# A change to a kernel

A Trainium2 kernel in Tile for eight cores. Each change is traced through the code before it is run; then its result is given, and at the end why.

## The inputs

From the reference program:

~~~python
kernel_name = 'mk_decoder_postln_d1_seqx_r8_98181a'
~~~

The reference program's inputs, by name, type and shape, before any split over the cores:

~~~text
x: bfloat16 [16, 128, 128]
ctx_1024: bfloat16 [16, 128, 128]
L0_attn_Wq: bfloat16 [128, 128]
L0_attn_bq: bfloat16 [128]
L0_attn_Wk: bfloat16 [128, 128]
L0_attn_bk: bfloat16 [128]
L0_attn_Wv: bfloat16 [128, 128]
L0_attn_bv: bfloat16 [128]
L0_attn_Wo: bfloat16 [128, 128]
L0_attn_bo: bfloat16 [128]
L0_attn_rel_k: bfloat16 [41, 8]
L0_attn_rel_v: bfloat16 [41, 8]
L0_xattn_Wq: bfloat16 [128, 128]
L0_xattn_bq: bfloat16 [128]
L0_xattn_Wk: bfloat16 [128, 128]
L0_xattn_bk: bfloat16 [128]
L0_xattn_Wv: bfloat16 [128, 128]
L0_xattn_bv: bfloat16 [128]
L0_xattn_Wo: bfloat16 [128, 128]
L0_xattn_bo: bfloat16 [128]
L0_ffn_router_w: bfloat16 [128, 8]
L0_ffn_router_b: bfloat16 [8]
L0_ffn_sw1: bfloat16 [128, 256]
L0_ffn_sb1: bfloat16 [256]
L0_ffn_sw2: bfloat16 [256, 128]
L0_ffn_sb2: bfloat16 [128]
L0_ffn_rw1: bfloat16 [8, 128, 256]
L0_ffn_rb1: bfloat16 [8, 256]
L0_ffn_rw2: bfloat16 [8, 256, 128]
L0_ffn_rb2: bfloat16 [8, 128]
~~~

## The kernel

This version passes the check below.

~~~python
import concourse.bass as bass
from concourse import mybir
BF = mybir.dt.bfloat16
F32 = mybir.dt.float32
I32 = mybir.dt.int32
ACTF = mybir.ActivationFunctionType
ALU = mybir.AluOpType
EN = mybir.EngineType
WARM = {'xT_p': 5, 'S1_0': 1, 'x1T_p_1': 1, 'XO_0': 1, 'OT_pb_1': 3}
KVX_BANK, WR_BANK = 1, 0
EPS = 1e-5
ORDER = """
WTv WTvc a.S1 WoR qB0c qB2c v a.E1 a.S2 vSa qB1c c.S3 a.E2 c.S0 c.E3 Wo2 c.E0 c.S1 Wo2c0 WTx c.E1 Wo2c1 a.S0
ctxc a.S3 WTxc a.E0 c.S2 a.E3 c.R0 a.R0 c.E2 c.rn0 a.R1 a.rn0 a.V a.rn1 a.rn2 a.rn3 c.V a.nA0 a.rn4 a.nA1 c.R1
a.p1 c.nA0 c.rn1 a.tA c.nA1 a.r1 a.oA:A c.rn2 c.rn3 WR c.rn4 a.ro1 kvx srw WRh a.l1_0 WRl a.l1_1 a.M0 a.l1_2
kXc a.l1_3 c.tA a.l1_4 vxc c.p1 a.l1_5 c.oA:V c.r1 a.l1_6 a.l1_7 c.ro1 a.T1 c.M0 a.t1 a.M1 c.l1_0 a.M3 a.xq
c.l1_1 c.M1 c.l1_2 a.qx c.l1_3 a.X013 c.l1_4 a.M2 c.l1_5 a.e1 c.l1_6 a.X2 c.l1_7 a.e3 c.T1 c.M3 c.t1 a.e0
a.lg1 c.xq a.e2 c.qx a.O0 a.O1 a.O3 a.p2 a.O2 c.X013 a.nB0 c.M2 a.nB1 c.e0 c.X2 a.tB c.e3 a.hb0 a.oB:V c.O0
c.e2 c.lg1 a.ro2 a.hb1 c.e1 a.l2_0 a.lg2 c.p2 a.l2_1 a.l2_2 tbl a.g0 c.O1 a.l2_3 c.O3 c.O2 a.l2_4 c.nB0 a.l2_5
c.nB1 chk1 a.l2_6 c.tB a.l2_7 c.hb0 c.oB:A a.g1 a.T2 a.g2 c.ro2 c.lg2 a.t2 c.hb1 a.th c.l2_0 a.h0 a.g3 c.l2_1
a.h1 a.w0 c.g0 a.G0 c.l2_2 a.w1 chk2 c.l2_3 a.w2 c.l2_4 a.G1 chk3 a.hb2 c.l2_5 a.h2 a.w3 c.l2_6 a.w4 a.hb3
c.l2_7 a.G2 a.wb c.g1 c.g2 a.wT c.T2 c.g3 c.th a.hb4 a.gs0 a.h4 a.wTc:A a.h3 c.t2 a.gs1 a.G4 a.yp c.h0 a.G3
c.w0 a.gs2 a.d0 c.w1 a.d1 c.G0 a.gs4 a.d2 c.w2 a.gs3 c.h1 c.w3 c.hb2 c.w4 c.G1 c.h2 c.wb c.G2 c.wT c.hb3 c.gs1
c.wTc:A c.hb4 c.h3 c.gs2 c.yp c.h4 c.gs0 c.G3 a.d3 a.d4 c.d0 c.G4 c.gs3 c.d1 c.d2 c.gs4 a.l3_0 c.d3 c.d4
a.l3_1 a.l3_2 a.l3_3 a.l3_4 a.l3_5 a.l3_6 a.l3_7
"""
SAFE = """
S0 E0 S1 E1 S2 E2 S3 E3 R0 R1 V rn0 rn1 rn2 rn3 rn4 nA0 nA1 p1 r1 tA oA ro1 l1_0 l1_1 l1_2 l1_3 l1_4 l1_5 l1_6
l1_7 T1 t1 xq qx M0 M1 M3 M2 X013 X2 e0 e1 e3 e2 O0 O1 O3 O2 nB0 nB1 p2 tB oB ro2 lg1 lg2 l2_0 l2_1 l2_2 l2_3
l2_4 l2_5 l2_6 l2_7 T2 t2 g0 g1 g2 g3 th w0 w1 w2 w3 w4 wb wT wTc hb0 h0 G0 gs0 hb1 h1 G1 gs1 hb2 h2 G2 gs2
hb3 h3 G3 gs3 hb4 h4 G4 gs4 yp d0 d1 d2 d3 d4 l3_0 l3_1 l3_2 l3_3 l3_4 l3_5 l3_6 l3_7
"""
LO, HI = 1e-25, 1e25
SCALE = 8.0 ** -0.5
ALL = [list(range(8))]
def input_shard_spec():
    s = (("core_a", "core_b", "hbm"), None, None)
    return {"x": s, "ctx_1024": s}
def V(t, p0, np_, off, dims):
    pst = t.ap[0][0]
    return bass.AP(t.tensor, t.offset + p0 * pst + off, [[pst, np_]] + [list(d) for d in dims])
def kernel(tc, ins, outs):
    nc = tc.nc
    out = outs[0][:, :, :]
    g_ = lambda k: ins[k][tuple(slice(None) for _ in ins[k].shape)]
    A = "L0_attn_"
    X = "L0_xattn_"
    FF = "L0_ffn_"
    sb = tc.alloc_tile_pool(name="sb", bufs=1)
    dr = tc.alloc_tile_pool(name="dr", bufs=1, space=bass.MemoryType.DRAM)
    psp = tc.alloc_tile_pool(name="ps", bufs=1, space=bass.MemoryType.PSUM)
    def st(shape, dt, name):
        return sb.tile(shape, dt, name=name)
    def mm(o, lhsT, rhs, start, stop):
        nc.tensor.matmul(o, lhsT=lhsT, rhs=rhs, start=start, stop=stop, skip_group_check=True)
    ones = st([128, 512], BF, "ones")
    def ps(shape, dt, bank, name):
        t = psp.tile([128, 512], F32, offset=bank * 2048, name=name)
        for _ in range(WARM.get(name, 0)):
            mm(t[:], ones[:, 0:128], ones[:], True, True)
        v = t[:] if dt == F32 else t[:].bitcast(dt)
        n = 1
        for k in shape[1:]:
            n *= k
        v = v[0:shape[0], 0:n]
        if len(shape) > 2:
            names = "abcd"[:len(shape) - 1]
            v = v.rearrange(f"p ({' '.join(names)}) -> p {' '.join(names)}", **dict(zip(names, shape[1:])))
        return v
    sy, gp, ve, sc = nc.sync, nc.gpsimd, nc.vector, nc.scalar
    AX = mybir.AxisListType.X
    col = lambda k: g_(k).rearrange("(n o) -> n o", o=1)
    bc = lambda k: g_(k).rearrange("(o n) -> o n", o=1).to_broadcast([128, g_(k).shape[0]])
    xt = st([128, 2, 128], BF, "xt")
    ctxt = st([128, 2, 128], BF, "ctxt")
    W = st([128, 8, 128], BF, "W")
    bcol = st([128, 5], BF, "bcol")
    bbc = st([128, 4, 128], BF, "bbc")
    relk_in = st([41, 8], BF, "relk_in")
    V2 = st([128, 128, 9], BF, "V2")
    rw_in = st([128, 8], BF, "rw_in")
    rbb_in = st([128, 8], BF, "rbb_in")
    rw = st([128, 8], BF, "rw")
    rbb = st([128, 8], BF, "rbb")
    WR = st([128, 2, 8], BF, "WR")
    srw = st([128, 8], F32, "srw")
    b1p = st([128, 128], BF, "b1p")
    rb2p = st([128, 128], BF, "rb2p")
    w1 = st([128, 9, 256], BF, "w1")
    w2 = st([128, 9, 2, 128], BF, "w2")
    relv = dr.tile([255, 9], BF, name="relv")
    rv = g_(A + "rel_v")
    ident = st([128, 128], BF, "ident")
    m16 = st([128, 16], F32, "m16")
    M16 = st([128, 16, 64], BF, "M16")
    m4 = st([128, 4], F32, "m4")
    mj = st([128, 4], F32, "mj")
    mb = st([128, 2], F32, "mb")
    mneg = st([128, 128], BF, "mneg")
    vx = st([128, 2, 16, 9], BF, "vx")
    vS = st([128, 2, 16, 9], BF, "vS")
    wgtP = [st([128, 128], BF, f"wgtP{u}") for u in range(2)]
    def prologue_loads():
        ve.memset(ones[:], 1.0)
        gp.memset(ident[:], 1.0)
        gp.affine_select(out=ident[:], in_=ident[:], pattern=[[-1, 128]], compare_op=ALU.is_equal,
                         fill=0.0, base=0, channel_multiplier=1)
        gp.memset(m16[:], 1.0)
        gp.affine_select(out=m16[:], in_=m16[:], pattern=[[-8, 16]], compare_op=ALU.is_ge,
                         fill=0.0, base=0, channel_multiplier=1)
        gp.affine_select(out=m16[:], in_=m16[:], pattern=[[8, 16]], compare_op=ALU.is_ge,
                         fill=0.0, base=7, channel_multiplier=-1)
        sy.dma_start(out=xt[:], in_=g_("x").rearrange("b q e -> q b e"))
        sc.dma_start(out=W[:, 0, :], in_=g_(A + "Wq"))
        sy.dma_start(out=W[:, 1, :], in_=g_(A + "Wk"))
        sc.dma_start(out=relk_in[:], in_=g_(A + "rel_k"))
        sy.dma_start(out=bcol[:, 0:1], in_=col(A + "bq"))
        sy.dma_start(out=bcol[:, 1:2], in_=col(A + "bk"))
        sy.dma_start(out=W[:, 2, :], in_=g_(A + "Wv"))
        sy.dma_start(out=W[:, 3, :], in_=g_(A + "Wo"))
        gp.dma_start(out=relv[107:148, 0:8], in_=rv)
        gp.dma_start(out=relv[0:107, 0:8], in_=rv[0:1, :].to_broadcast([107, 8]))
        gp.dma_start(out=relv[148:255, 0:8], in_=rv[40:41, :].to_broadcast([107, 8]))
        gp.dma_start(out=relv[:, 8:9].rearrange("r o -> o r"), in_=ones[0:1, 0:255])
        sy.dma_start(out=bbc[:, 0, :], in_=bc(A + "bv"))
        sy.dma_start(out=ctxt[:], in_=g_("ctx_1024").rearrange("b q e -> q b e"))
        sy.dma_start(out=W[:, 5, :], in_=g_(X + "Wk"))
        sy.dma_start(out=W[:, 6, :], in_=g_(X + "Wv"))
        sy.dma_start(out=W[:, 4, :], in_=g_(X + "Wq"))
        sy.dma_start(out=W[:, 7, :], in_=g_(X + "Wo"))
        ve.tensor_copy(out=M16[:], in_=V(m16, 0, 128, 0, [[1, 16], [0, 64]]))
        ve.tensor_reduce(out=m4[:], in_=m16[:].rearrange("p (a i) -> p i a", i=4), axis=AX, op=ALU.add)
        for s in range(4):
            ve.tensor_reduce(out=mj[:, s:s + 1], in_=m16[:, 4 * (3 - s):4 * (3 - s) + 4], axis=AX, op=ALU.add)
        ve.tensor_reduce(out=mb[:], in_=m16[:].rearrange("p (a b c) -> p b a c", b=2, c=2),
                         axis=mybir.AxisListType.XY, op=ALU.add)
    def late_loads():
        gp.memset(b1p[:], 0.0)
        gp.memset(rb2p[:], 0.0)
        gp.memset(mneg[:], 0.0)
        gp.affine_select(out=mneg[:], in_=mneg[:], pattern=[[1, 128]], compare_op=ALU.is_ge,
                         fill=-1e30, base=0, channel_multiplier=-1)
        gp.memset(vS[:], 1.0)
        gp.dma_start(out=bbc[:, 1, :], in_=bc(A + "bo"))
        gp.dma_start(out=bcol[:, 2:3], in_=col(X + "bq"))
        gp.dma_start(out=bcol[:, 3:4], in_=col(X + "bk"))
        gp.dma_start(out=bbc[:, 2, :], in_=bc(X + "bv"))
        gp.dma_start(out=bcol[:, 4:5], in_=col(X + "bo"))
        gp.dma_start(out=bbc[:, 3, :], in_=bc(X + "bo"))
        gp.memset(vx[:], 1.0)
        for u in range(2):
            gp.memset(wgtP[u][:], 0.0)
            gp.memset(wgtP[u][:, 8:9], 1.0)
        sy.dma_start(out=V2[:].rearrange("k q d -> k (q d)"),
                     in_=bass.AP(relv.tensor, relv.offset, [[9, 128], [1, 128 * 9]]))
        sy.dma_start(out=rw_in[:], in_=g_(FF + "router_w"))
        sy.dma_start(out=rbb_in[:], in_=bc(FF + "router_b"))
        gp.tensor_scalar(out=rw[:], in0=rw_in[:], scalar1=-0.5, scalar2=None, op0=ALU.mult)
        gp.tensor_scalar(out=rbb[:], in0=rbb_in[:], scalar1=-0.5, scalar2=None, op0=ALU.mult)
        sy.dma_start(out=b1p[0:16, :], in_=g_(FF + "rb1").rearrange("e (c n) -> (e c) n", c=2))
        sy.dma_start(out=b1p[16:18, :], in_=g_(FF + "sb1").rearrange("(c n) -> c n", c=2))
        sy.dma_start(out=rb2p[0:8, :], in_=g_(FF + "rb2"))
        sy.dma_start(out=rb2p[8:9, :], in_=g_(FF + "sb2").rearrange("(o n) -> o n", o=1))
        sy.dma_start(out=w1[:, 8, :], in_=g_(FF + "sw1"))
        rw1 = g_(FF + "rw1").rearrange("e d h -> d e h")
        rw2 = g_(FF + "rw2").rearrange("e (c h) d -> h e c d", c=2)
        for k in range(2):
            s_ = slice(4 * k, 4 * k + 4)
            sy.dma_start(out=w1[:, s_, :], in_=rw1[:, s_, :])
        sy.dma_start(out=w2[:, 8, :, :], in_=g_(FF + "sw2").rearrange("(c h) d -> h c d", c=2))
        for e in range(8):
            sy.dma_start(out=w2[:, e, :, :], in_=rw2[:, e])
    xT = st([128, 2, 128], BF, "xT")
    WT = st([128, 8, 128], BF, "WT")
    relk = st([41, 16, 8], BF, "relk")
    relp = st([128, 256], BF, "relp")
    kS = st([128, 2, 128], BF, "kS")
    qT = st([128, 2, 2, 64], BF, "qT")
    qB = st([128, 2, 16, 2, 64], BF, "qB")
    q_p = [None, None]
    def proj_self():
        xT_p = ps([128, 2, 128], BF, 0, "xT_p")
        for b in range(2):
            nc.tensor.transpose(xT_p[:, b, :], xt[:, b, :], ident[:])
        ve.tensor_copy(out=xT[:], in_=xT_p[:])
        ve.tensor_copy(out=relk[:], in_=V(relk_in, 0, 41, 0, [[0, 16], [1, 8]]))
        WTa_p = ps([128, 2, 128], BF, 1, "WTa_p")
        nc.tensor.transpose(WTa_p[:, 0, :], W[:, 0, :], ident[:])
        sc.copy(out=WT[:, 0, :], in_=WTa_p[:, 0, :])
        relp_p = ps([128, 41], F32, 2, "relp_p")
        mm(relp_p[:], relk[:].rearrange("r h d -> r (h d)"), ident[0:41, 0:41], True, True)
        ve.tensor_copy(out=relp[:, 107:148], in_=relp_p[:])
        nc.tensor.transpose(WTa_p[:, 1, :], W[:, 1, :], ident[:])
        sc.copy(out=WT[:, 1, :], in_=WTa_p[:, 1, :])
        for u in range(2):
            q_p[u] = ps([128, 2, 64], F32, 4 + u, f"q_p{u}")
            mm(q_p[u][:], WT[:, 0, :], V(xT, 0, 128, u, [[128, 2], [2, 64]]), True, True)
        k_p = ps([128, 2, 128], F32, 6, "k_p")
        mm(k_p[:].rearrange("p b q -> p (b q)"), WT[:, 1, :], xT[:].rearrange("e b q -> e (b q)"), True, True)
        sc.activation(kS[:], k_p[:], ACTF.Identity, bias=bcol[:, 1:2])
        gp.tensor_copy(out=relp[:, 0:107], in_=relp[:, 107:108].to_broadcast([128, 107]))
        gp.tensor_copy(out=relp[:, 148:256], in_=relp[:, 147:148].to_broadcast([128, 108]))
    def q_bias(u):
        ve.tensor_scalar(out=qT[:, u], in0=q_p[u][:], scalar1=bcol[:, 0:1], scalar2=None, op0=ALU.add)
    def q_block(u, i):
        ve.tensor_tensor(out=V(qB, 0, 128, 2048 * u + 32 * i, [[128, 16], [64, 2], [1, 32]]),
                         in0=V(qT, 0, 128, 128 * u + 32 * i, [[0, 16], [64, 2], [1, 32]]),
                         in1=V(M16, 0, 128, 32 * i, [[64, 16], [0, 2], [1, 32]]), op=ALU.mult)
    def prep_v():
        t = ps([128, 2, 128], BF, 6, "WTv_p")
        for i in range(2):
            nc.tensor.transpose(t[:, i, :], W[:, 2 + i, :], ident[:])
        yield
        sc.copy(out=WT[:, 2:4, :], in_=t[:])
        yield
        v_p = ps([128, 2, 128], F32, 7, "v_p")
        for b in range(2):
            mm(v_p[:, b, :], xT[:, b, :], WT[:, 2, :], b == 0, True)
        yield
        ve.tensor_tensor(out=vS[:, :, :, 0:8], in0=v_p[:].rearrange("p b (h d) -> p b h d", d=8),
                         in1=V(bbc, 0, 128, 0, [[0, 2], [8, 16], [1, 8]]), op=ALU.add)
        yield
    WoR = st([128, 8, 8, 16], BF, "WoR")
    Wo2 = st([128, 8, 2, 128], BF, "Wo2")
    def prep_wo():
        sc.copy(out=WoR[:], in_=V(W, 0, 128, 3 * 128, [[1, 8], [0, 8], [8, 16]]))
        yield
        t = ps([128, 8, 128], BF, 6, "Wo2_p")
        for d in range(8):
            nc.tensor.transpose(t[:, d, :], WoR[:, d].rearrange("p a h -> p (a h)"), ident[:])
        yield
        for b in range(2):
            ve.tensor_scalar(out=Wo2[:, :, b, :], in0=t[:], scalar1=mb[:, b:b + 1], scalar2=None, op0=ALU.mult)
            yield
    ctxT = st([128, 2, 128], BF, "ctxT")
    kX = st([128, 2, 128], BF, "kX")
    def prep_x_T():
        t = ps([128, 6, 128], BF, 4, "WTx_p")
        for b in range(2):
            nc.tensor.transpose(t[:, b, :], ctxt[:, b, :], ident[:])
        for i in (1, 2, 0, 3):
            nc.tensor.transpose(t[:, 2 + i, :], W[:, 4 + i, :], ident[:])
        yield
        sc.copy(out=ctxT[:], in_=t[:, 0:2])
        yield
        sc.copy(out=WT[:, 4:8, :], in_=t[:, 2:6])
        yield
    def prep_x():
        t2 = ps([128, 2, 2, 128], F32, KVX_BANK, "kvx_p")
        mm(t2[:, 0].rearrange("p b q -> p (b q)"), WT[:, 5, :], ctxT[:].rearrange("e b q -> e (b q)"), True, True)
        mm(t2[:, 1], ident[:], V(bbc, 0, 128, 256, [[0, 2], [1, 128]]), False, False)
        for b in range(2):
            mm(t2[:, 1, b, :], ctxT[:, b, :], WT[:, 6, :], False, True)
        yield
        sc.activation(kX[:], t2[:, 0], ACTF.Identity, bias=bcol[:, 3:4])
        yield
        sc.copy(out=vx[:, :, :, 0:8], in_=t2[:, 1].rearrange("p b (h d) -> p b h d", d=8))
        yield
    WR_t = [None]
    def prep_router():
        t = WR_t[0] = ps([128, 2, 8], F32, WR_BANK, "WR_p")
        mm(t[:, 0], W[:, 7, :], rw[:], True, False)
        mm(t[:, 1], ones[:, 0:128], rw[:], False, True)
        yield
        sc.copy(out=WR[:, 0], in_=t[:, 0])
        yield
        ve.tensor_tensor(out=WR[:, 1], in0=t[:, 0], in1=WR[:, 0], op=ALU.subtract)
        yield
    def prep_srw():
        sc.copy(out=srw[:], in_=WR_t[0][:, 1])
        yield
    class Unit:
        def __init__(s, u, sfx=""):
            s.u, s.sfx, s.b0 = u, sfx + str(u), 0 if sfx else 4 * u
            s.P = s.st([128, 64, 32], BF, "P")
            s.PX = s.st([128, 4, 4, 64, 2], BF, "PX")
            s.G = s.st([128, 18, 128], BF, "G")
            s.Gs = s.st([128, 16, 128], BF, "Gs")
            s.safe = bool(sfx)
            s.S, s.B, s.XS, s.h, s.gens = {}, {}, {}, {}, {}
        def step(s, n, e="V"):
            cp = cp_a if e == "A" else cp_v
            k = int(n[-1]) if n[-1].isdigit() else None
            f = n.rstrip("0123456789")
            one = {"S": s.scores, "E": s.sexp, "R": s.rel_mm, "M": s.xmask, "e": s.xexp, "O": s.xo,
                   "hb": s.h_bias, "h": s.h_mm, "G": s.gelu, "gs": s.gs, "d": s.down}
            gen = {"rn": s.rel_norm, "nA": lambda: s.norm(s.O, "a"), "nB": lambda: s.norm(s.XO, "b"),
                   "l1_": s.ln1, "l2_": s.ln2, "l3_": s.ln3, "g": s.router1, "w": s.router2}
            fun = {"V": s.val_mm, "p1": s.r1_pre, "r1": s.r1_rel, "tA": lambda: s.on_T(0, "a"), "oA": lambda: s.on_cp("a", cp),
                   "ro1": lambda: s.r_out(3), "T1": s.x1_T, "t1": s.x1_cp, "xq": s.xq, "qx": s.qx,
                   "X013": lambda: s.xs([0, 1, 3]), "X2": lambda: s.xs([2]), "p2": s.r2_pre,
                   "tB": lambda: s.on_T(1, "b"), "oB": lambda: s.on_cp("b", cp), "ro2": lambda: s.r_out(7),
                   "lg1": s.router_mm1, "lg2": s.router_mm2, "T2": s.x2_T, "t2": s.x2_cp, "th": s.tanh,
                   "wb": s.wb_mm, "wT": s.wT_mm, "wTc": lambda: s.wT_cp(cp), "yp": s.y_pre}
            if n in fun:
                fun[n]()
            elif f in one:
                one[f](k)
            else:
                if f not in s.gens:
                    s.gens[f] = gen[f]()
                next(s.gens[f])
        def st(s, shape, dt, name):
            return st(shape, dt, name + "_" + s.sfx)
        def ps(s, shape, dt, k, name):
            return ps(shape, dt, s.b0 + k, name + "_" + s.sfx)
        def scores(s, j):
            u = s.u
            S = s.S[j] = s.ps([128, 16, 32], F32, j, f"S{j}")
            for b in range(2):
                mm(V(S, 0, 128, 16 * b, [[1, 16], [32, 16]]), kS[:, b, :], qB[:, u, :, b, 16 * j:16 * j + 16], b == 0, False)
            for qq in range(16):
                q = 2 * (16 * j + qq) + u
                mm(S[:, qq, :], relp[:, 127 - q:255 - q], V(qB, 0, 128, 2048 * u + 16 * j + qq, [[64, 2], [128, 16]]),
                   False, qq == 15)
        def sexp(s, j):
            s.exp(s.P[:, 16 * j:16 * j + 16, :], s.S[j])
        def exp(s, out, S):
            if not s.safe:
                sc.activation(out, S[:], ACTF.Exp, scale=SCALE)
                return
            n = s.n = getattr(s, "n", 0) + 1
            Sb = s.st([128, 512], BF, f"Sb{n}")
            Sf = V(S, 0, 128, 0, [[1, 512]])
            ve.tensor_copy(out=Sb[:], in_=Sf)
            t = ps([128, 4, 128], BF, 4, f"tp{n}_" + s.sfx)
            mx = s.st([128, 4], BF, f"mx{n}")
            for k in range(4):
                nc.tensor.transpose(t[:, k], Sb[:, 128 * k:128 * k + 128], ident[:])
            ve.tensor_reduce(out=mx[:], in_=t[:], axis=AX, op=ALU.max)
            t2 = ps([128, 4, 128], BF, 5, f"tm{n}_" + s.sfx)
            for k in range(4):
                nc.tensor.transpose(t2[:, k], mx[:, k:k + 1].to_broadcast([128, 128]), ident[:])
            mb_ = s.st([128, 512], BF, f"mb{n}")
            ve.tensor_copy(out=mb_[:], in_=V(t2, 0, 128, 0, [[1, 512]]))
            D = s.st([128, 512], F32, f"D{n}")
            ve.tensor_tensor(out=D[:], in0=Sf, in1=mb_[:], op=ALU.subtract)
            dims = [[x[0], x[1]] for x in S.ap[1:]]
            sc.activation(out, V(D, 0, 128, 0, dims), ACTF.Exp, scale=SCALE)
        def rel_mm(s, k):
            s.B[k] = s.ps([128, 8, 4, 9], F32, k, f"B{k}")
            for g in range(8):
                mm(s.B[k][:, g], s.P[:, 32 * k + 4 * g:32 * k + 4 * g + 4, :].rearrange("k q m -> k (q m)"),
                   V(V2, 0, 128, 9 * (121 - s.u - 64 * k - 8 * g), [[18, 4], [1, 9]]), g == 0, True)
        def rel_norm(s):
            rB = s.st([128, 16], F32, "rB")
            s.Bn = s.st([128, 64, 8], BF, "Bn")
            rm = s.st([128, 4, 16], F32, "rm")
            for k in range(2):
                ve.reciprocal(out=rB[:, 8 * k:8 * k + 8], in_=s.B[k][:, :, 0, 8])
                yield
            ve.tensor_tensor(out=rm[:], in0=V(rB, 0, 128, 0, [[0, 4], [1, 16]]),
                             in1=V(mj, 0, 128, 0, [[1, 4], [0, 16]]), op=ALU.mult)
            yield
            for k in range(2):
                ve.tensor_tensor(out=V(s.Bn, 0, 128, 256 * k + 24, [[-8, 4], [32, 8], [1, 8]]),
                                 in0=V(s.B[k], 0, 128, 0, [[9, 4], [36, 8], [1, 8]]),
                                 in1=V(rm, 0, 128, 8 * k, [[16, 4], [1, 8], [0, 8]]), op=ALU.mult)
                yield
        def val_mm(s):
            s.O = s.ps([128, 16, 2, 9], F32, 2, "O")
            for h in range(16):
                mm(s.O[:, h], V(s.P, 0, 128, h, [[16, 128]]), vS[:, :, h, :], h == 0, h == 15)
        def norm(s, O, tag):
            i = 2 * s.u + (tag == "b")
            rO = s.st([128, 16], F32, "rO" + tag) if s.safe else rall[:, i]
            ve.reciprocal(out=rO[:], in_=O[:, :, 0, 8])
            yield
            s.On = s.st([128, 2, 16, 8], BF, "On" + tag)
            ve.tensor_tensor(out=s.On[:], in0=V(O, 0, 128, 0, [[9, 2], [18, 16], [1, 8]]),
                             in1=V(rO, 0, 128, 0, [[0, 2], [1, 16], [0, 8]]), op=ALU.mult)
            yield
        def r1_pre(s):
            u = s.u
            s.r = s.ps([128, 128], F32, 3, "r1")
            mm(s.r[:], ident[:], bbc[:, 1, :], True, False)
            for b in range(2):
                mm(s.r[64 * b:64 * b + 64], V(xT, 0, 128, 128 * b + u, [[2, 64]]), ident[:], False, False)
        def r1_rel(s):
            for d in range(8):
                for b in range(2):
                    mm(s.r[64 * b:64 * b + 64], V(s.Bn, 0, 128, d, [[8, 64]]), Wo2[:, d, b, :], False, False)
        def on_T(s, bank, tag):
            s.OT_p = s.ps([128, 2, 128], BF, bank, "OT_p" + tag)
            for b in range(2):
                nc.tensor.transpose(s.OT_p[:, b], s.On[:, b].rearrange("p h d -> p (h d)"), ident[:])
        def on_cp(s, tag, cp):
            s.OT = s.st([128, 2, 64], BF, "OT" + tag)
            cp(out=s.OT[:], in_=V(s.OT_p, 0, 128, 0, [[129, 2], [2, 64]]))
        def r_out(s, w):
            mm(s.r[:], s.OT[:].rearrange("p b q -> p (b q)"), WT[:, w, :], False, True)
        def ln(s, dst, tag):
            r = s.r
            stats = s.st([128, 6], F32, "st" + tag)
            mv = s.mv = s.st([128, 2], F32, "mv" + tag)
            ve.bn_stats(out=stats[:], in_=r[:])
            yield
            ve.bn_aggr(out=mv[:], in_=stats[:])
            yield
            vv = s.st([128, 1], F32, "ve" + tag)
            w = s.st([128, 1], F32, "w" + tag)
            a = s.rstd = s.st([128, 1], F32, "a" + tag)
            ve.tensor_scalar(out=vv[:], in0=mv[:, 1:2], scalar1=EPS, scalar2=64.0 / 9.0, op0=ALU.add, op1=ALU.mult)
            yield
            ve.tensor_scalar(out=w[:].bitcast(I32), in0=vv[:].bitcast(I32), scalar1=-0.5, scalar2=float(0x5F3759DF),
                             op0=ALU.mult, op1=ALU.add)
            yield
            ve.scalar_tensor_tensor(out=a[:], in0=w[:], scalar=vv[:], in1=w[:], op0=ALU.mult, op1=ALU.mult)
            yield
            ve.scalar_tensor_tensor(out=a[:], in0=a[:], scalar=-10.0 / 3.0, in1=a[:], op0=ALU.add, op1=ALU.mult)
            yield
            ve.scalar_tensor_tensor(out=a[:], in0=a[:], scalar=5.0, in1=w[:], op0=ALU.add, op1=ALU.mult)
            yield
            ve.tensor_scalar(out=dst, in0=r[:], scalar1=mv[:, 0:1], scalar2=a[:], op0=ALU.subtract, op1=ALU.mult)
            yield
        def ln1(s):
            s.x1 = s.st([128, 128], BF, "x1")
            return s.ln(s.x1[:], "a")
        def x1_T(s):
            s.x1T_p = s.ps([128, 128], BF, 2, "x1T_p")
            nc.tensor.transpose(s.x1T_p[:], s.x1[:], ident[:])
        def x1_cp(s):
            s.x1T = s.st([128, 128], BF, "x1T")
            ve.tensor_copy(out=s.x1T[:], in_=s.x1T_p[:])
        def xq(s):
            s.xq_p = s.ps([128, 128], F32, 2, "xq_p")
            mm(s.xq_p[:], WT[:, 4, :], s.x1T[:], True, True)
        def qx(s):
            s.qX = s.st([128, 4, 128], BF, "qX")
            ve.scalar_tensor_tensor(out=s.qX[:], in0=V(s.xq_p, 0, 128, 0, [[0, 4], [1, 128]]), scalar=bcol[:, 2:3],
                                    in1=V(m4, 0, 128, 0, [[1, 4], [0, 128]]), op0=ALU.add, op1=ALU.mult)
        def xmask(s, g):
            s.XS[g] = s.ps([128, 2, 4, 64], F32, g, f"XS{g}")
            mm(s.XS[g][:], ident[:], V(mneg, 0, 128, s.u, [[0, 8], [2, 64]]), True, False)
        def xs(s, gs):
            for g in gs:
                pr = slice(32 * g, 32 * g + 32)
                for b in range(2):
                    mm(s.XS[g][:, b], kX[pr, b, :], s.qX[pr, :, 64 * b:64 * b + 64], False, b == 1)
        def xexp(s, g):
            s.exp(V(s.PX, 0, 128, 512 * g, [[1, 2], [128, 4], [2, 64]]), s.XS[g])
        def xo(s, g):
            if g == 0:
                s.XO = s.ps([128, 16, 2, 9], F32, 0, "XO")
            for h in range(4 * g, 4 * g + 4):
                mm(s.XO[:, h], s.PX[:, g, h % 4].rearrange("k q b -> k (q b)"), vx[:, :, h, :], h == 0, False)
        def r2_pre(s):
            s.r = s.ps([128, 128], F32, 2, "r2")
            mm(s.r[:], ident[:], bbc[:, 3, :], True, False)
            mm(s.r[:], ident[:], s.x1[:], False, False)
        def ln2(s):
            s.x2 = s.st([128, 128], BF, "x2")
            return s.ln(s.x2[:], "b")
        def x2_T(s):
            s.x2T_p = s.ps([128, 128], BF, 2, "x2T_p")
            nc.tensor.transpose(s.x2T_p[:], s.x2[:], ident[:])
        def x2_cp(s):
            s.x2T = s.st([128, 128], BF, "x2T")
            ve.tensor_copy(out=s.x2T[:], in_=s.x2T_p[:])
        def router_mm1(s):
            s.lg = s.ps([128, 8], F32, 3, "lg")
            mm(s.lg[:], s.x1T[:], rw[:], True, False)
            mm(s.lg[:], V(bcol, 0, 128, 4, [[0, 128]]), rw[:], False, False)
        def router_mm2(s):
            for k in range(2):
                mm(s.lg[:], s.OT[:].rearrange("p b q -> p (b q)"), WR[:, k], False, k == 1)
        def router1(s):
            lg = s.st([128, 8], F32, "lgs")
            ve.scalar_tensor_tensor(out=lg[:], in0=srw[:], scalar=s.mv[:, 0:1], in1=s.lg[:], op0=ALU.mult, op1=ALU.subtract)
            yield
            ve.scalar_tensor_tensor(out=lg[:], in0=lg[:], scalar=s.rstd[:], in1=rbb[:], op0=ALU.mult, op1=ALU.subtract)
            yield
            s.m8 = s.st([128, 8], F32, "m8")
            ve.max(out=s.m8[:], in_=lg[:])
            s.lg = lg
            yield
            s.mk = s.st([128, 8], F32, "mk")
            ve.tensor_scalar(out=s.mk[:], in0=s.lg[:], scalar1=s.m8[:, 1:2], scalar2=None, op0=ALU.is_ge)
            yield
        def tanh(s):
            s.th = s.st([128, 8], F32, "th")
            sc.activation(s.th[:], s.lg[:], ACTF.Tanh, scale=-1.0, bias=s.m8[:, 0:1])
        def router2(s):
            th, mk = s.th, s.mk
            om = s.st([128, 8], F32, "om")
            ve.tensor_scalar(out=om[:], in0=th[:], scalar1=-1.0, scalar2=-1.0, op0=ALU.mult, op1=ALU.add)
            yield
            ve.reciprocal(out=om[:], in_=om[:])
            yield
            ex = s.st([128, 8], F32, "ex")
            sm = s.st([128, 1], F32, "sm")
            ve.scalar_tensor_tensor(out=ex[:], in0=th[:], scalar=-1.0, in1=om[:], op0=ALU.add, op1=ALU.mult,
                                    accum_out=sm[:])
            yield
            ve.reciprocal(out=sm[:], in_=sm[:])
            yield
            ve.scalar_tensor_tensor(out=wgtP[s.u][:, 0:8], in0=ex[:], scalar=sm[:], in1=mk[:], op0=ALU.mult, op1=ALU.mult)
            yield
        def wb_mm(s):
            s.wb = s.ps([128, 8, 128], BF, 2, "wb_p")
            w = wgtP[s.u]
            for e in range(8):
                nc.tensor.transpose(s.wb[:, e, :], w[:, e:e + 1].to_broadcast([128, 128]), ident[:])
        def wT_mm(s):
            s.wT_p = s.ps([128, 128], BF, 3, "wT_p")
            nc.tensor.transpose(s.wT_p[:], wgtP[s.u][:], ident[:])
        def wT_cp(s, cp):
            s.wT = s.st([128, 128], BF, "wT")
            cp(out=s.wT[:], in_=s.wT_p[:])
        CH = [[16, 17, 0, 1], [2, 3, 4, 5], [6, 7, 8, 9], [10, 11, 12, 13], [14, 15]]
        def h_bias(s, k):
            c = s.CH[k]
            s.h[k] = s.ps([128, 4, 128], F32, k % 2, f"h{k}")
            if k == 0:
                mm(s.h[k][:, 0:2], b1p[:], V(ident, 0, 128, 16, [[1, 2], [0, 128]]), True, False)
                mm(s.h[k][:, 2:4], b1p[:], V(ident, 0, 128, 0, [[1, 2], [0, 128]]), False, False)
            else:
                mm(s.h[k][:, 0:len(c)], b1p[:], V(ident, 0, 128, c[0], [[1, len(c)], [0, 128]]), True, False)
        def h_mm(s, k):
            c = s.CH[k]
            for i, n in enumerate(c):
                mm(s.h[k][:, i, :], w1[:, n // 2, 128 * (n % 2):128 * (n % 2) + 128], s.x2T[:], False, i == len(c) - 1)
        def gelu(s, k):
            c = s.CH[k]
            if k == 0:
                sc.activation(s.G[:, 16:18], s.h[k][:, 0:2], ACTF.Gelu)
                sc.activation(s.G[:, 0:2], s.h[k][:, 2:4], ACTF.Gelu)
            else:
                sc.activation(s.G[:, c[0]:c[0] + len(c)], s.h[k][:, 0:len(c)], ACTF.Gelu)
        def gs(s, k):
            c = s.CH[k][2:] if k == 0 else s.CH[k]
            n, e, m = c[0], c[0] // 2, len(c) // 2
            ve.tensor_tensor(out=s.Gs[:, n:n + 2 * m].rearrange("p (e c) t -> p e c t", c=2),
                             in0=s.G[:, n:n + 2 * m].rearrange("p (e c) t -> p e c t", c=2),
                             in1=V(s.wb, 0, 128, 128 * e, [[128, m], [0, 2], [1, 128]]), op=ALU.mult)
        def y_pre(s):
            s.r = s.ps([128, 128], F32, 3, "y")
            mm(s.r[:], ident[:], s.x2[:], True, False)
            mm(s.r[:], s.wT[:], rb2p[:], False, False)
        def down(s, k):
            for n in s.CH[k]:
                e, c = divmod(n, 2)
                mm(s.r[:], (s.G if e == 8 else s.Gs)[:, n, :], w2[:, e, c, :], False, n == 15)
        def ln3(s):
            return s.ln(fin[:, s.u, :], "c")
    fin = st([128, 2, 128], BF, "fin")
    rall = st([128, 4, 16], F32, "rall")
    rck = st([128, 2, 64], F32, "rck")
    rok = st([128, 64], BF, "rok")
    flag = st([1, 2], F32, "flag")
    flagi = st([1, 1], I32, "flagi")
    def check1():
        rf = rall[:].rearrange("p a h -> p (a h)")
        gp.tensor_scalar(out=rck[:, 0], in0=rf, scalar1=LO, scalar2=None, op0=ALU.is_ge)
        gp.tensor_scalar(out=rck[:, 1], in0=rf, scalar1=HI, scalar2=None, op0=ALU.is_le)
        gp.tensor_tensor(out=rok[:], in0=rck[:, 0], in1=rck[:, 1], op=ALU.mult)
    def check2():
        chk[0] = ps([128, 64], F32, 7, "chk_p")
        mm(chk[0], ones[:, 0:128], rok[:], True, True)
    def check3():
        ve.tensor_reduce(out=flag[:, 0:1], in_=chk[0][0:1], axis=AX, op=ALU.min)
        ve.tensor_scalar(out=flagi[:], in0=flag[:, 0:1], scalar1=127.5, scalar2=None, op0=ALU.is_ge)
    chk = [None]
    def fallback():
        for u in range(2):
            s = Unit(u, "z")
            for n in SAFE.split():
                s.step(n)
    def act_table(func):
        t = st([128, 1], F32, "tbl")
        sc.activation(t[:], m16[:, 0:1], func)
    cp_a = lambda out, in_: sc.copy(out=out, in_=in_)
    cp_v = lambda out, in_: ve.tensor_copy(out=out, in_=in_)
    with tc.manual_schedule(engines={EN.PE, EN.Activation, EN.DVE, EN.Pool, EN.SP}):
        prologue_loads()
        proj_self()
        q_bias(0)
        q_block(0, 0)
        q_block(0, 1)
        late_loads()
        units = {"a": Unit(0), "c": Unit(1)}
        c = units["c"]
        gv, gw, gt, gx, gr, gs_ = prep_v(), prep_wo(), prep_x_T(), prep_x(), prep_router(), prep_srw()
        shared = {"qB0c": lambda: q_bias(1), "qB1c": lambda: q_block(1, 0), "qB2c": lambda: q_block(1, 1), "srw": lambda: next(gs_),
                  "tbl": lambda: act_table(ACTF.Gelu), "chk1": check1, "chk2": check2, "chk3": check3}
        for g, names in ((gv, "WTv WTvc v vSa"), (gw, "WoR Wo2 Wo2c0 Wo2c1"), (gt, "WTx ctxc WTxc"),
                         (gx, "kvx kXc vxc"), (gr, "WR WRh WRl")):
            for n in names.split():
                shared[n] = lambda g=g: next(g)
        for n in ORDER.split():
            n, _, e = n.partition(":")
            if n in shared:
                shared[n]()
            else:
                units[n[0]].step(n[2:], e or "V")
        ok = nc.values_load(flagi[0:1, 0:1], engines=[EN.PE, EN.Activation, EN.DVE])
        with tc.If(ok > 0) as cmp:
            for _ in c.ln3():
                pass
        with cmp.Else():
            fallback()
    every = st([128, 8, 2, 128], BF, "every")
    with tc.collective(replica_groups=ALL, shared_outs=[every[:]], sems=1) as cc:
        (recv,) = cc.sems
        cc.remote_dma_broadcast_einops(every[:].rearrange("p r u d -> p r (u d)"), fin[:].rearrange("p u d -> p (u d)"),
                                       remote_sem=recv, repeat="R p f -> S p R f")
        cc.wait_inc(recv, 16, acquire=[every[:]])
    for b in range(2):
        (nc.sync, nc.scalar)[b].dma_start(out=out.rearrange("(r b) (q u) d -> b q r (u d)", b=2, u=2)[b],
                                          in_=every[64 * b:64 * b + 64].rearrange("q r u d -> q r (u d)"))
    psp.release()
    dr.release()
    sb.release()
~~~

## The check

Each version is built for the chip and then run in the instruction-level simulator with its race detector on. The run must end, and the outputs must be finite and agree with the reference within bounds. A version can fail by a data race, a semaphore race, a deadlock, NaN or inf, wrong values, a read of memory that it has not written, or a refusal by the build. The simulator fills memory that was never written with NaN and refuses most reads of bytes that still belong to an earlier tile. Tile gives a tile its slot at its first write; tiles of one tag take their slots in the order in which the code first writes them, while other ready work may be reordered; a deadlock over slots is found when the kernel is built. The race detector takes semaphore waits and drains, with what follows from them, as order. Queue order serves between TensorE's matmuls and transposes, except in the row-tile case below; on another engine it does not order a compute instruction's write after an earlier compute instruction's read, whatever the distance. It also counts as data races, when nothing orders them, two engines on one PSUM bank and 32-partition quadrant, reads included; two matmuls from different row tiles of one tiling mode into one bank and quadrant; and two Pool instructions in which different Q7 cores both read or both write the same 16 partitions, the cores being counted from each operand's start partition. A wait on an engine's compute instruction covers its earlier compute instructions. Most reads of SBUF or PSUM bytes last written under another tensor's name are refused, padding included.

## Change 1, to the kernel above

~~~diff
--- before.py
+++ after.py
@@ -6,26 +6,26 @@
 ACTF = mybir.ActivationFunctionType
 ALU = mybir.AluOpType
 EN = mybir.EngineType
-WARM = {'xT_p': 5, 'S1_0': 1, 'x1T_p_1': 1, 'XO_0': 1, 'OT_pb_1': 3}
+WARM = {'xT_p': 5, 'WTv_p': 1, 'x1T_p_1': 1, 'OT_pb_1': 3}
 KVX_BANK, WR_BANK = 1, 0
 EPS = 1e-5
 ORDER = """
-WTv WTvc a.S1 WoR qB0c qB2c v a.E1 a.S2 vSa qB1c c.S3 a.E2 c.S0 c.E3 Wo2 c.E0 c.S1 Wo2c0 WTx c.E1 Wo2c1 a.S0
-ctxc a.S3 WTxc a.E0 c.S2 a.E3 c.R0 a.R0 c.E2 c.rn0 a.R1 a.rn0 a.V a.rn1 a.rn2 a.rn3 c.V a.nA0 a.rn4 a.nA1 c.R1
-a.p1 c.nA0 c.rn1 a.tA c.nA1 a.r1 a.oA:A c.rn2 c.rn3 WR c.rn4 a.ro1 kvx srw WRh a.l1_0 WRl a.l1_1 a.M0 a.l1_2
-kXc a.l1_3 c.tA a.l1_4 vxc c.p1 a.l1_5 c.oA:V c.r1 a.l1_6 a.l1_7 c.ro1 a.T1 c.M0 a.t1 a.M1 c.l1_0 a.M3 a.xq
-c.l1_1 c.M1 c.l1_2 a.qx c.l1_3 a.X013 c.l1_4 a.M2 c.l1_5 a.e1 c.l1_6 a.X2 c.l1_7 a.e3 c.T1 c.M3 c.t1 a.e0
-a.lg1 c.xq a.e2 c.qx a.O0 a.O1 a.O3 a.p2 a.O2 c.X013 a.nB0 c.M2 a.nB1 c.e0 c.X2 a.tB c.e3 a.hb0 a.oB:V c.O0
-c.e2 c.lg1 a.ro2 a.hb1 c.e1 a.l2_0 a.lg2 c.p2 a.l2_1 a.l2_2 tbl a.g0 c.O1 a.l2_3 c.O3 c.O2 a.l2_4 c.nB0 a.l2_5
-c.nB1 chk1 a.l2_6 c.tB a.l2_7 c.hb0 c.oB:A a.g1 a.T2 a.g2 c.ro2 c.lg2 a.t2 c.hb1 a.th c.l2_0 a.h0 a.g3 c.l2_1
-a.h1 a.w0 c.g0 a.G0 c.l2_2 a.w1 chk2 c.l2_3 a.w2 c.l2_4 a.G1 chk3 a.hb2 c.l2_5 a.h2 a.w3 c.l2_6 a.w4 a.hb3
-c.l2_7 a.G2 a.wb c.g1 c.g2 a.wT c.T2 c.g3 c.th a.hb4 a.gs0 a.h4 a.wTc:A a.h3 c.t2 a.gs1 a.G4 a.yp c.h0 a.G3
-c.w0 a.gs2 a.d0 c.w1 a.d1 c.G0 a.gs4 a.d2 c.w2 a.gs3 c.h1 c.w3 c.hb2 c.w4 c.G1 c.h2 c.wb c.G2 c.wT c.hb3 c.gs1
-c.wTc:A c.hb4 c.h3 c.gs2 c.yp c.h4 c.gs0 c.G3 a.d3 a.d4 c.d0 c.G4 c.gs3 c.d1 c.d2 c.gs4 a.l3_0 c.d3 c.d4
-a.l3_1 a.l3_2 a.l3_3 a.l3_4 a.l3_5 a.l3_6 a.l3_7
+WoR WTv a.S0 qB0c WTvc qB2c a.S3 a.E0 qB1c Wo2 a.E3 v WTx Wo2c1 a.S2 ctxc vSa WTxc a.S1 Wo2c0 a.E2 c.S3 a.E1
+c.S1 c.E3 a.R0 a.R1 c.E1 c.S0 a.rn0 a.rn1 a.rn2 c.S2 a.rn3 c.E0 a.rn4 a.V c.E2 c.R0 c.R1 a.nA0 c.V c.rn0 a.nA1
+c.rn1 c.rn2 a.tA c.rn3 a.r1 c.nA0 a.oA:A c.rn4 c.nA1 a.ro1 WR c.tA a.l1_0 WRh c.r1 srw c.oA:A a.l1_1 WRl
+a.l1_2 a.l1_3 a.l1_4 a.l1_5 a.l1_6 a.M0 a.l1_7 c.M0 c.ro1 a.T1 c.M1 a.t1 kvx c.l1_0 a.xq a.M3 c.l1_1 kXc a.qx
+vxc c.l1_2 a.M1 c.l1_3 a.X013 c.l1_4 a.M2 c.l1_5 a.e0 c.l1_6 a.X2 c.l1_7 a.e1 c.T1 a.O0 c.M3 c.t1 a.e3 a.O1
+c.xq a.e2 c.qx a.lg1 a.O3 a.p2 a.O2 c.X013 a.nB0 c.M2 a.nB1 c.e0 c.X2 a.tB c.e1 a.hb0 a.oB:V c.O0 c.e3 a.ro2
+a.lg2 a.hb1 a.l2_0 c.e2 c.O1 c.O3 a.l2_1 c.lg1 a.l2_2 tbl a.g0 c.O2 a.l2_3 c.p2 a.l2_4 c.nB0 a.l2_5 c.nB1 chk1
+a.l2_6 c.tB a.l2_7 c.hb0 c.oB:A a.g1 a.T2 a.g2 c.lg2 c.ro2 a.t2 c.hb1 a.th a.g3 c.l2_0 a.h1 a.w0 a.h0 c.l2_1
+a.w1 a.G1 c.l2_2 c.g0 c.l2_3 a.w2 chk2 c.l2_4 a.G0 a.w3 a.hb3 c.l2_5 a.w4 c.l2_6 a.h3 chk3 a.wT a.hb2 c.l2_7
+a.G3 a.h2 a.wTc:V c.g1 c.T2 a.wb a.G2 c.t2 c.g2 c.h1 c.g3 c.th a.gs3 c.h0 c.G1 a.hb4 a.gs0 a.h4 a.gs2 a.yp
+a.d0 c.G0 c.w0 a.gs1 c.hb3 c.h3 a.G4 c.w1 a.d1 c.w2 c.G3 c.w3 a.d2 a.gs4 c.w4 c.hb2 c.h2 c.wb c.G2 c.wT a.d3
+c.gs1 c.wTc:A a.d4 c.hb4 c.gs0 c.yp c.h4 c.gs2 c.d0 c.G4 c.gs3 c.d1 a.l3_0 c.d2 c.gs4 c.d3 a.l3_1 c.d4
 """
+TAIL = "a.l3_2 a.l3_3 c.l3_0 a.l3_4 c.l3_1 a.l3_5 c.l3_2 a.l3_6 c.l3_3 a.l3_7 c.l3_4 c.l3_5 c.l3_6 c.l3_7"
 SAFE = """
-S0 E0 S1 E1 S2 E2 S3 E3 R0 R1 V rn0 rn1 rn2 rn3 rn4 nA0 nA1 p1 r1 tA oA ro1 l1_0 l1_1 l1_2 l1_3 l1_4 l1_5 l1_6
+S0 E0 S1 E1 S2 E2 S3 E3 R0 R1 V rn0 rn1 rn2 rn3 rn4 nA0 nA1 r1 tA oA ro1 l1_0 l1_1 l1_2 l1_3 l1_4 l1_5 l1_6
 l1_7 T1 t1 xq qx M0 M1 M3 M2 X013 X2 e0 e1 e3 e2 O0 O1 O3 O2 nB0 nB1 p2 tB oB ro2 lg1 lg2 l2_0 l2_1 l2_2 l2_3
 l2_4 l2_5 l2_6 l2_7 T2 t2 g0 g1 g2 g3 th w0 w1 w2 w3 w4 wb wT wTc hb0 h0 G0 gs0 hb1 h1 G1 gs1 hb2 h2 G2 gs2
 hb3 h3 G3 gs3 hb4 h4 G4 gs4 yp d0 d1 d2 d3 d4 l3_0 l3_1 l3_2 l3_3 l3_4 l3_5 l3_6 l3_7
@@ -271,7 +271,7 @@
         yield
     class Unit:
         def __init__(s, u, sfx=""):
-            s.u, s.sfx, s.b0 = u, sfx + str(u), 0 if sfx else 4 * u
+            s.u, s.sfx = u, sfx + str(u)
             s.P = s.st([128, 64, 32], BF, "P")
             s.PX = s.st([128, 4, 4, 64, 2], BF, "PX")
             s.G = s.st([128, 18, 128], BF, "G")
@@ -286,7 +286,7 @@
                    "hb": s.h_bias, "h": s.h_mm, "G": s.gelu, "gs": s.gs, "d": s.down}
             gen = {"rn": s.rel_norm, "nA": lambda: s.norm(s.O, "a"), "nB": lambda: s.norm(s.XO, "b"),
                    "l1_": s.ln1, "l2_": s.ln2, "l3_": s.ln3, "g": s.router1, "w": s.router2}
-            fun = {"V": s.val_mm, "p1": s.r1_pre, "r1": s.r1_rel, "tA": lambda: s.on_T(0, "a"), "oA": lambda: s.on_cp("a", cp),
+            fun = {"V": s.val_mm, "r1": s.r1_rel, "tA": lambda: s.on_T(0, "a"), "oA": lambda: s.on_cp("a", cp),
                    "ro1": lambda: s.r_out(3), "T1": s.x1_T, "t1": s.x1_cp, "xq": s.xq, "qx": s.qx,
                    "X013": lambda: s.xs([0, 1, 3]), "X2": lambda: s.xs([2]), "p2": s.r2_pre,
                    "tB": lambda: s.on_T(1, "b"), "oB": lambda: s.on_cp("b", cp), "ro2": lambda: s.r_out(7),
@@ -303,7 +303,7 @@
         def st(s, shape, dt, name):
             return st(shape, dt, name + "_" + s.sfx)
         def ps(s, shape, dt, k, name):
-            return ps(shape, dt, s.b0 + k, name + "_" + s.sfx)
+            return ps(shape, dt, (0, 1, 2, 6)[k] if s.safe else 4 * s.u + k, name + "_" + s.sfx)
         def scores(s, j):
             u = s.u
             S = s.S[j] = s.ps([128, 16, 32], F32, j, f"S{j}")
@@ -370,13 +370,12 @@
             ve.tensor_tensor(out=s.On[:], in0=V(O, 0, 128, 0, [[9, 2], [18, 16], [1, 8]]),
                              in1=V(rO, 0, 128, 0, [[0, 2], [1, 16], [0, 8]]), op=ALU.mult)
             yield
-        def r1_pre(s):
+        def r1_rel(s):
             u = s.u
             s.r = s.ps([128, 128], F32, 3, "r1")
             mm(s.r[:], ident[:], bbc[:, 1, :], True, False)
             for b in range(2):
                 mm(s.r[64 * b:64 * b + 64], V(xT, 0, 128, 128 * b + u, [[2, 64]]), ident[:], False, False)
-        def r1_rel(s):
             for d in range(8):
                 for b in range(2):
                     mm(s.r[64 * b:64 * b + 64], V(s.Bn, 0, 128, d, [[8, 64]]), Wo2[:, d, b, :], False, False)
@@ -595,8 +594,8 @@
                 units[n[0]].step(n[2:], e or "V")
         ok = nc.values_load(flagi[0:1, 0:1], engines=[EN.PE, EN.Activation, EN.DVE])
         with tc.If(ok > 0) as cmp:
-            for _ in c.ln3():
-                pass
+            for n in TAIL.split():
+                units[n[0]].step(n[2:])
         with cmp.Else():
             fallback()
     every = st([128, 8, 2, 128], BF, "every")
~~~

### Trace

**Step 1. Hunks in order.**
- `WARM`: drops `S1_0` and `XO_0`, adds `WTv_p` (one 512-column matmul into bank 6).
- `ORDER`: the tokens are rearranged. `a.p1` and `c.p1` vanish, `c.oA` goes to ScalarE, `a.wTc` to VectorE, and `a.l3_2` to `a.l3_7` leave.
- `TAIL`: a new string holding six `a.l3` steps and eight `c.l3` steps.
- `SAFE` and `fun`: `p1` is removed, and `r1_pre` is merged into `r1_rel`.
- `Unit.ps`: `b0` is gone. Fallback banks become `(0, 1, 2, 6)[k]`; the others stay `4*u + k`.
- `If` body: runs `TAIL` in place of `c.ln3()`.

**Step 2. Warm-up matmuls.** Did `S1_0` or `XO_0` initialise anything needed? In `scores`, the b=0 matmul has start true. The Trainium skill's PSUM page says this clears the bits of the whole bank on the written quadrants, all four here. The b=1 matmul then overwrites its own 16 columns of each 32, and the `qq` matmuls add. In `xo`, h=0 has start true, and heads 1 to 15 overwrite clear bits. All 288 columns are written. The new `WTv_p` matmul reads `ones`, which the prologue sets, and bank 6's `k_p` was already read into `kS`. The transposes follow on TensorE in queue order.

**Step 3. Generator tokens.** `Wo2c1` now stands before `Wo2c0`. Is the wrong half copied? Both names map to `next(g)` on `gw`, so the first call does b=0 and the second b=1. `WoR` being first only moves the copy of `W[:,3]` ahead. `qB0c` precedes `qB2c` and `qB1c`. `c.S3` needs block 1 (`qB2c`) and `c.S1` block 0 (`qB1c`), and both come earlier.

**Step 4. Unit a's banks, by tenant.**
- Bank 0: `xT_p`, S0, B0, OT_pa, `WR_p`, XS0, XO, h0, h2, h4. S0's reader `a.E0` precedes `a.R0`; `a.rn0` and `a.rn3` precede `a.tA`; `a.oA` precedes `WR`; WRh, srw and WRl precede `a.M0`; `a.e0` precedes `a.O0`; `a.nB1` precedes `a.hb0`; `a.G0` precedes `a.hb2`; `a.G2` precedes `a.hb4`.
- Bank 1: WTa_p, S1, B1, kvx, XS1, OT_pb, h1, h3. `a.E1` precedes `a.R1`; `a.rn4` precedes `kvx`; `kXc` and `vxc` precede `a.M1`; `a.e1` precedes `a.tB`; `a.oB` precedes `a.hb1`; `a.G1` precedes `a.hb3`.
- Bank 2: relp_p, S2, O, x1T, xq, XS2, r2, x2T, wb. `a.E2` precedes `a.V`, `a.nA1` precedes `a.T1`, `a.t1` precedes `a.xq`, `a.qx` precedes `a.M2`, `a.e2` precedes `a.p2`, `a.l2_7` precedes `a.T2`, and `a.t2` precedes `a.wb`.
- Bank 3: S3, r1, XS3, lg, wT_p, y. `a.E3` precedes `a.r1`, `a.l1_7` precedes `a.M3`, `a.e3` precedes `a.lg1`, `a.g0` precedes `a.wT`, and `a.wTc:V` precedes `a.yp`.

No tile is displaced before its last reader.

**Step 5. Unit c's banks.**
- Bank 4: q_p0, WTx_p, S0, B0, OT_pa, XS0, XO, h0, h2, h4. `WTxc` precedes `c.S0`, `c.E0` precedes `c.R0`, `c.rn3` precedes `c.tA`, `c.oA` precedes `c.M0`, `c.e0` precedes `c.O0`, `c.nB1` precedes `c.hb0`, `c.G0` precedes `c.hb2`, and `c.G2` precedes `c.hb4`.
- Bank 5: `qB0c` precedes `c.S1`, `c.E1` precedes `c.R1`, `c.rn4` precedes `c.M1`, `c.e1` precedes `c.tB`, `c.oB` precedes `c.hb1`, and `c.G1` precedes `c.hb3`.
- Bank 6: WTvc precedes `Wo2`, both Wo2 copies precede `c.S2`, `c.E2` precedes `c.V`, `c.nA1` precedes `c.T1`, `c.qx` precedes `c.M2`, `c.e2` precedes `c.p2`, `c.l2_7` precedes `c.T2`, and `c.t2` precedes `c.wb`.
- Bank 7: `vSa` precedes `c.S3`, `c.E3` precedes `c.r1`, `c.l1_7` precedes `c.M3`, `c.e3` precedes `c.lg1`. `c.g0`, the only PSUM reader of lg, precedes `chk2`; `chk3` precedes `c.wT`; `c.wTc` precedes `c.yp`.

**Step 6. Data order and Python attributes.** R0 needs score blocks 0 and 1, R1 blocks 2 and 3: for a, all four E tokens precede `a.R0`; for c, E0 to E3 precede `c.R0`. O1, O2 and O3 each follow their `e`. `s.mv` at `a.g0` comes from ln2, after `a.l2_1`; `c.g0` follows `c.l2_1`. `g1` follows `l2_7` in both units, so `rstd` is complete. `a.d1` follows `a.gs1`, `a.d4` follows `a.gs4`, `c.d4` follows `c.gs4`. `chk1` follows all four norms that fill `rall`.

**Step 7. WR_p's readers.** Formerly srw, WRh, WRl; now WRh and srw on ScalarE, then WRl on VectorE. WRl waits for WRh through `in1=WR[:, 0]`. That wait no longer covers srw, and both read bank 0, which the PSUM page counts as a collision even for reads. Does anything order them? Both access one tile. Tile's bank tracking serializes any same-bank pair of two engines within a tensor, so the srw-to-WRl edge exists and VectorE waits for srw. That makes this the edge the new order leans on.

**Step 8. Merged `r1_rel`.** The start matmul covers all 128 partitions of bank 3 or 7, then the two 64-partition halves accumulate. Nothing else enters that bank before `ro1`. `Bn` is complete (`a.rn4`, `c.rn4` earlier), and both halves of `Wo2` are written. No `p1` token remains in `ORDER` or `SAFE`.

**Step 9. Changed copies.** `sc.copy` from PSUM bf16 to SBUF and `ve.tensor_copy` from PSUM to SBUF are both legal reads. SBUF outputs keep their names.

**Step 10. Tail.** `ln` yields eight times. Unit a takes steps 0 and 1 in `ORDER` and 2 to 7 in `TAIL`; unit c takes 0 to 7. `f` becomes `l3_`, so the same generator continues. `fin[:, 0]` is now written only inside the branch: `a.l3_7` does it in the If and `fallback` does it for both units in the Else. The broadcast therefore has both halves on either path.

**Step 11. Fallback banks.** y_0 (bank 3) and y_1 (bank 7) are still read inside the If. Could the Else demand those banks? Its banks are 0, 1, 2, 6, and 4 and 5 in `exp`. Their last main tenants, h4_0, h3_0, wb_p_0, wb_p_1, h4_1 and h3_1, are finished by `a.G4`, `a.G3`, `a.gs4`, `c.gs4`, `c.G4` and `c.G3`, all before the If. Within `SAFE`, bank 6 goes S3, r1, XS3, lg, wT, y, each after the previous reader. `s.safe` is set in `__init__` before any `ps` call.

**Step 12. Weighing.** No fault was found. Each engine's stream follows one program order with waits only on earlier instructions, so a cycle is not expected. The riskiest new access is WRl against srw on bank 0, closed because both read the single tile `WR_t[0]`, tracked per bank. Next is the deferred read of y_0, closed by `(0, 1, 2, 6)[k]`. The forecast is a pass.

Verdict before the run: it passes the check (chance of passing: 85 in 100).

### Result

The version passed the check.

## Why change 1 passed

A near version deadlocked:

~~~text
concourse.bass_interp.DeadlockException: Deadlock detected!
Tile S3_z0_1142 (needed by I-1143, InstMatmult from kernel.py::55) is waiting for a slot of tag 'offset=6144 bytes=2048 bufs=1 align_bytes=32' of pool 'ps' (bufs=1); all of that tag's slots are held by y_0_900.
If the tiles on a line above must be live at the same time, raise bufs= for their tag or give some of them another tag.
If tiles on the same bytes must be live at the same time, give one of them other bytes, for example with offset= or a larger ring window.
Core 0, ins I-1144, InstMatmult from kernel.py::55 deadlocked waiting for instruction I-1143, InstMatmult from kernel.py::55 to start in instruction I-1144
[cut]
~~~

From that version to this one:

~~~diff
--- before.py
+++ after.py
@@ -272,5 +272,5 @@
     class Unit:
         def __init__(s, u, sfx=""):
-            s.u, s.sfx, s.b0 = u, sfx + str(u), 0 if sfx else 4 * u
+            s.u, s.sfx = u, sfx + str(u)
             s.P = s.st([128, 64, 32], BF, "P")
             s.PX = s.st([128, 4, 4, 64, 2], BF, "PX")
@@ -304,5 +304,5 @@
             return st(shape, dt, name + "_" + s.sfx)
         def ps(s, shape, dt, k, name):
-            return ps(shape, dt, s.b0 + k, name + "_" + s.sfx)
+            return ps(shape, dt, (0, 1, 2, 6)[k] if s.safe else 4 * s.u + k, name + "_" + s.sfx)
         def scores(s, j):
             u = s.u
~~~

The easiest place to break is bank 3 across the branch. `a.yp` puts `y_0` at `4 * s.u + k` = 3, byte offset 6144. Its last reader, `a.l3_7`, now sits in `TAIL`, inside the If arm, so `y_0` is still live when the arms begin.

The near version kept `0 if sfx else 4 * u`, so the fallback's `S3` asked for bank 0 + 3 = 3. The message shows this: `S3_z0_1142` waits for the slot with `offset=6144`, "held by y_0_900". The build found the deadlock, so there was no program. That the slot could not come free because the last read lies in the other arm is read from the code.

`(0, 1, 2, 6)[k] if s.safe` sends every fallback k=3 tile to bank 6. Its last main tenant, `wb_p_1`, is last read by `c.gs4`, before the If. `exp` adds banks 4 and 5, whose last tenants `h4_1` and `h3_1` are read by `c.G4` and `c.G3`, also before it. The Else arm thus touches neither bank 3 nor bank 7, where `y_0` and `y_1` stay live.

In the passing kernel `a.l3_7` closed `ORDER`, so only `y_1` in bank 7 crossed into the If, and the fallback used banks 0 to 5. The deciding rule, one holder per slot, comes from the message (`bufs=1`).

On a chip. No chip run of this version is shown, and a pass in the simulator leaves that open.

The trace in hindsight. The forecast was right. Step 11 decided it: it asked whether the Else needs the banks of `y_0` and `y_1`, and checked the last tenants of 0, 1, 2, 6, 4 and 5. 

Step 12's "waits only on earlier instructions, so a cycle is not expected" proves nothing alone: a near version differing only in the two bank lines deadlocked, so the freedom from deadlock rests on step 11. Step 12 also ranks that risk second, behind WRl against srw.

The result settles that the slots resolve, and that the simulator found no race between `srw` and `WRl`; step 7's edge rests on Tile's bank tracking, not on a printed wait.

To carry over. When a PSUM tile's last read moves into one arm of an If, list the fixed banks that the other arm allocates and check that none is the bank of a tile still live at the branch.
